# A change to a kernel

A Trainium2 kernel in raw Bass. Each change is traced through the code before it is run; then its result is given, and at the end why.

## The inputs

From the reference program:

~~~python
kernel_name = 'mk_sandwich_d1_jaxref_r4_703b8e'
_drawn_inputs = setup_inputs
def setup_inputs(seed: int=0):
    np.random.seed(seed)
    _w = jnp.asarray
    def _L0_attn_setup():
        import jax, jax.numpy as jnp
        import numpy as np
        B, L, D_MODEL, D_STATE = (8, 1024, 256, 64)
        key = jax.random.key(seed)
        k1, k2, k3, k4 = jax.random.split(key, 4)
        u = jax.random.normal(k1, (B, L, D_MODEL), dtype=jnp.float32)
        A_log = jnp.log(jnp.arange(1, D_STATE + 1, dtype=jnp.float32))
        D = jax.random.normal(k2, (D_MODEL,), dtype=jnp.float32)
        C_re = jax.random.normal(k3, (D_MODEL, D_STATE), dtype=jnp.float32)
        C_im = jax.random.normal(k4, (D_MODEL, D_STATE), dtype=jnp.float32)
        log_dt = jnp.log(jnp.full((D_MODEL,), 0.01, dtype=jnp.float32))
        return {'u': u, 'A_log': A_log, 'D': D, 'C_re': C_re, 'C_im': C_im, 'log_dt': log_dt}
    _L0_attn_in = _L0_attn_setup()
    def _L0_ffn_setup():
        import jax, jax.numpy as jnp
        import numpy as np
        E = 8
        K = 2
        DIM = 256
        DFF = 512
        def _moe(x, Wg, bg, w1, w2):
            B, S, D = x.shape
            t = x.reshape(-1, D)
            logits = t @ Wg.T + bg
            probs = jax.nn.softmax(logits, axis=-1)
            topw, topi = jax.lax.top_k(probs, K)
            topw = topw / jnp.sum(topw, axis=-1, keepdims=True)
            combine = jnp.sum(jax.nn.one_hot(topi, E, dtype=t.dtype) * topw[..., None], axis=1)
            def body(acc, packed):
                w1e, w2e, ce = packed
                h = t @ w1e.T
                gate, up = jnp.split(h, 2, axis=-1)
                a = jax.nn.silu(gate) * up
                o = a @ w2e.T
                return (acc + ce[:, None] * o, None)
            out, _ = jax.lax.scan(body, jnp.zeros_like(t), (w1, w2, combine.T))
            return out.reshape(B, S, D)
        key = jax.random.key(seed)
        ks = jax.random.split(key, 5)
        B, S = (4, 512)
        x = jax.random.normal(ks[0], (B, S, DIM), dtype=jnp.float32)
        Wg = jax.random.normal(ks[1], (E, DIM), dtype=jnp.float32) * 0.02
        bg = jax.random.normal(ks[2], (E,), dtype=jnp.float32) * 0.02
        w1 = jax.random.normal(ks[3], (E, DFF, DIM), dtype=jnp.float32) * 0.02
        w2 = jax.random.normal(ks[4], (E, DIM, DFF // 2), dtype=jnp.float32) * 0.02
        return {'x': x, 'Wg': Wg, 'bg': bg, 'w1': w1, 'w2': w2}
    _L0_ffn_in = _L0_ffn_setup()
    _d = {'L0_attn_u': _L0_attn_in['u'], 'L0_attn_A_log': _L0_attn_in['A_log'], 'L0_attn_D': _L0_attn_in['D'], 'L0_attn_C_re': _L0_attn_in['C_re'], 'L0_attn_C_im': _L0_attn_in['C_im'], 'L0_attn_log_dt': _L0_attn_in['log_dt'], 'L0_ffn_Wg': _L0_ffn_in['Wg'], 'L0_ffn_bg': _L0_ffn_in['bg'], 'L0_ffn_w1': _L0_ffn_in['w1'], 'L0_ffn_w2': _L0_ffn_in['w2']}
    _x0 = _d['L0_attn_u']
    _d['L0_attn_u'] = jax.random.normal(jax.random.fold_in(jax.random.key(seed), 1), (8, 2048, 256), dtype=_x0.dtype)
    del _x0
    return _d
def setup_inputs(seed=0):
    import zlib
    import numpy as np
    out = dict(_drawn_inputs(seed))
    spreads = {'L0_attn_log_dt': (-4.605170249938965, 0.2)}
    factors = {}
    for name, (base, spread) in spreads.items():
        noise = np.random.default_rng([zlib.crc32(name.encode()), seed]).standard_normal(out[name].shape)
        drawn = base * np.exp(spread * noise) if base else spread * noise
        out[name] = jnp.asarray(drawn.astype(out[name].dtype))
    for name, factor in factors.items():
        out[name] = (out[name] * factor).astype(out[name].dtype)
    return out
~~~

## The kernel

This version passes the check below. Parts that the changes do not touch are left out, as marked.

~~~python
from contextlib import ExitStack
import numpy as np
import concourse.bass as bass
from concourse import mybir
F32 = mybir.dt.float32
I32 = mybir.dt.int32
ALU = mybir.AluOpType
ACT = mybir.ActivationFunctionType
AX = mybir.AxisListType
PE, SP = mybir.EngineType.PE, mybir.EngineType.SP
P = 128
B, L, C = 8, 2048, 256
NS = 64
E, K2 = 8, 2
DFF = 512
HF = DFF // 2
CH = L // P
NT = B * CH
KC = C // P
GB = 4
NG = NT // GB
PARTS = 4
GP = NG // PARTS
TP = NT // PARTS
CAPT = TP + 1
CAPR = CAPT * P
MT = TP * K2 + E
MP = MT // 2
SG = 8
NSG = C // SG
PR = SG // 2
NQ = 16
EPS = 1e-5
class Steps:
    def __init__(self, engine, sem, per, at, done=0):
        self.engine, self.sem, self.per, self.at, self.done = engine, sem, per, at, done
    def __call__(self, instruction):
        instruction.then_inc(self.sem, 1)
        self.done += 1
    def wait(self):
        self.engine.wait_ge(self.sem, self.at * self.per + self.done)
    def end(self):
        assert self.done == self.per, (self.done, self.per)
def ssm_moe_block(nc, u, A_log, D, C_re, log_dt, Wg, bg, w1, w2, out):
    ctx = ExitStack()
    with ctx:
        def sem(name):
            return ctx.enter_context(nc.semaphore(name))
        def sems(name, n=2):
            return [sem(f"{name}{i}") for i in range(n)]
        def region(name, words, dt=F32):
            return ctx.enter_context(nc.sbuf_tensor(name, [P, words], dt))
        class Carve:
            def __init__(self, base, size):
                self.base, self.size, self.at = base, size, 0
            def take(self, *shape):
                n = int(np.prod(shape))
                v = self.base[:, self.at:self.at + n]
                self.at += n
                assert self.at <= self.size, (self.at, self.size)
                names = " ".join(f"d{i}" for i in range(len(shape)))
                if len(shape) == 1:
                    return v
                return v.rearrange(f"p ({names}) -> p {names}", **{f"d{i}": s for i, s in enumerate(shape)})
            def two(self, *shape):
                return [self.take(*shape), self.take(*shape)]
        def scratch(name, shape):
            return nc.dram_tensor(name, shape, F32, kind="Internal").ap()
# ... lines 69 to 77 left out
        PSZ = C * TP
        hid = region("hid", PARTS * PSZ)
        H = hid[:, :].rearrange("p (q c t) -> p q c t", q=PARTS, c=C)
# ... lines 81 to 84 left out
        small = Carve(region("small", 3720), 3720)
        ident = small.take(P)
        before = small.take(P)
# ... lines 88 to 99 left out
        norm4 = [[small.take(GB) for _ in range(4)] for _ in range(4)]
# ... lines 101 to 157 left out
        fb = Carve(hid[:, PSZ:2 * PSZ], PSZ)
        fx = fb.two(GB, C)
        gat = fb.two(K2, GB, C)
        pro = Carve(wide, 2 * SG * P)
        wrow1 = pro.take(DFF // P, C)
# ... lines 163 to 173 left out
        banks = ctx.enter_context(nc.psum_tensor("banks", [P, 8 * 512], F32))
        def bank(i, n=1):
            return banks[:, 512 * i:512 * (i + n)]
# ... lines 177 to 198 left out
        s_toep, s_arg, s_exp, s_coef = sems("s_toep"), sems("s_arg"), sems("s_exp"), sems("s_coef")
        s_in, s_state, s_out, s_copied = sems("s_in"), sems("s_state"), sems("s_out"), sems("s_copied")
        weights_in, tabs_ready = sem("weights_in"), sem("tabs_ready")
        b_x, b_saved, b_pre, b_rstd, b_y = sems("b_x"), sems("b_saved"), sems("b_pre"), sems("b_rstd"), sems("b_y")
        b_dve, b_eg = sems("b_dve"), sems("b_eg")
        b_tp, b_tT, b_lt, b_rank, b_sent = sems("b_tp"), sems("b_tT"), sems("b_lt"), sems("b_rank"), sems("b_sent")
        q_dve, q_padded = sem("q_dve"), sem("q_padded")
        m_in, m_xp, m_xT, m_h, m_gate, m_a = (
            sems("m_in"), sems("m_xp"), sems("m_xT"), sems("m_h"), sems("m_gate"), sems("m_a"))
        m_ap, m_aT, m_o, m_oc, m_out = sems("m_ap"), sems("m_aT"), sems("m_o"), sems("m_oc"), sems("m_out")
        f_x, f_idx, f_got, f_dve, f_scale, f_z, f_saved = (
            sems("f_x"), sems("f_idx"), sems("f_got"), sems("f_dve"), sems("f_scale"), sems("f_z"), sems("f_saved"))
        def apart(engine):
            engine.sem_inc(passed, 1)
        CONSTS = 20
        TABLES = 6
        K_STEPS = 3
        A_DVE = 11
        B_PRE = 25
        B_DVE = 31
        Q_DVE = 22
        F_DVE = 20
        B_VAR1, B_BIAS, B_SUM = 10, 11, 15
        B_ROWS, B_LG, B_GAP, B_SEEN, B_RUN, B_IDX = 4, 5, 13, 19, 23, 28
        F_SUM, F_VAR, F_BIAS = 8, 18, 19
        ROUNDS = NG // 4
        K_ROUNDS = ROUNDS // 2
        K_HALF = K_ROUNDS // 2
        GU = GP // 2
        MU = MP // 2
        SENT = 16 * K2 * GB
        CY = 8
        NCY = GP // 2
        def after(engine, sem_, value):
            if not (isinstance(value, int) and value == 0):
                engine.wait_ge(sem_, value)
        def loop(engine, count, body):
            body(0)
            with engine.Fori(0, count - 1) as i:
                body(i + 1)
        def cycles(engine, cycle, m, b, f):
            first = m == 0 or b == 0 or f == 0
            if first:
                cycle(0, m, b, f, False)
            with engine.Fori(0, NCY - 1 - first) as i:
                cycle(i + 1 if first else i, m, b, f, False)
            cycle(NCY - 1, m, b, f, True)
        def following(i, b, last):
            return (b, i + 1) if not last else (b + 1, 0) if b + 1 < PARTS else None
        class Pair:
            def __init__(self, p, i, c):
                self.p, self.s, self.u, self.j = p, c % 2, MU * p + CY // 2 * i + c // 2, CY * i + c
        block = ctx.enter_context(nc.Block())
        @block.sync
        def _(sp):
# ... lines 254 to 262 left out
            def w_load(n):
                after(sp, w_psum, n)
                for v, w in ((wrow1, w1), (wrow2, w2)):
                    sp.dma_start(v, w.rearrange("e (j p) k -> p e j k", p=P)[:, bass.ds(n, 1)].rearrange("p o j k -> p (o j) k")).then_inc(w_loaded, 16)
            def w_store(n):
                sp.wait_ge(w_copied, 2 * n + 2)
                for v, w in ((wst1, w1_dram), (wst2, w2_dram)):
                    sp.dma_start(w[:, :, bass.ds(n, 1), :].rearrange("p k o n -> p k (o n)"), v).then_inc(w_stored, 16)
            def a_round(n, first=False, last=False):
                for s in range(4):
                    after(sp, a_done[s], n)
                    sp.dma_start(slots[:, s], u_rows[:, bass.ds(4 * GB * n + GB * s, GB), :]).then_inc(a_loaded[s], 16)
                if not first:
                    w_store(n - 1)
                if not last:
                    w_load(n + 1)
# ... lines 279 to 284 left out
            def b_load(n, s):
                after(sp, b_saved[s], 16 * n)
                if not isinstance(n, int):
                    apart(sp)
                after(sp, b_dve[s], B_DVE * (n - 1) + B_ROWS if not isinstance(n, int) or n else 0)
                sp.dma_start(slots[:, s], u_rows[:, bass.ds(2 * GB * n + GB * s, GB), :]).then_inc(b_x[s], 16)
            def b_save(n, s):
                sp.wait_ge(b_pre[s], B_PRE * n + B_SUM)
                sp.dma_start(x2_rows[:, bass.ds(2 * GB * n + GB * s, GB), :], slots[:, s]).then_inc(b_saved[s], 16)
# ... lines 294 to 307 left out
            def m_load(pair, tiles):
                after(sp, m_xp[pair.s], pair.u)
                if not isinstance(pair.u, int):
                    apart(sp)
                lists = list_dram[pair.p].rearrange("(n r) c -> n r c", r=P)
                for t, at in enumerate(tiles):
                    sp.dma_start(xin[pair.s][:, t, :], lists[bass.ds(at, 1)].rearrange("o r c -> r (o c)")).then_inc(m_in[pair.s], 16)
            def two_pairs(p, i, c):
                v = nc.values_load_multi_w_load_instructions(in_tile[0:1, p, bass.ds(2 * CY * i + 2 * c, 4)], engines=(SP,),
                                                             min_val=0, max_val=E * CAPT - 1)[1]
                return {c: v[0:2], c + 1: v[2:4]}
            def m_first(p):
                sp.wait_ge(q_dve, Q_DVE * p + 2)
                sp.wait_ge(tabs_ready, 3)
                for e in range(0, E, 4):
                    ends_at = nc.values_load_multi_w_load_instructions(idx_pad[0:1, e:e + 4], engines=(SP,), min_val=0, max_val=E * CAPR - P)[1]
                    for at in ends_at:
                        sp.dma_start(list_dram[p][bass.ds(at, P), :], zero_row).then_inc(q_padded, 16)
                sp.wait_ge(q_dve, Q_DVE * (p + 1))
                sp.wait_ge(q_padded, 16 * E * (p + 1))
                for s in range(2):
                    sp.wait_ge(b_sent[s], SENT * GU * (p + 1))
                tiles = two_pairs(p, 0, 0)
                tiles.update(two_pairs(p, 0, 2))
                for c in range(4):
                    m_load(Pair(p, 0, c), tiles[c])
            def f_store(n, s):
                sp.wait_ge(f_dve[s], F_DVE * (n + 1))
                sp.dma_start(out_rows[:, bass.ds(2 * GB * n + GB * s, GB), :], fx[s]).then_inc(f_saved[s], 16)
            def f_load(n, s):
                after(sp, f_saved[s], 16 * n)
                if not isinstance(n, int):
                    apart(sp)
                sp.wait_ge(b_saved[s], 16 * (n + 1))
                sp.dma_start(fx[s], x2_rows[:, bass.ds(2 * GB * n + GB * s, GB), :]).then_inc(f_x[s], 16)
            def cycle(i, m, b, f, last):
                tiles = {}
                ahead = b is not None and following(i, b, last) is not None
                if m is None and b is not None:
                    for s in range(2):
                        b_load(GU * b + i + 1, s)
                        b_save(GU * b + i + s, 1 - s)
                    return
                for k in range(CY):
                    if m is not None:
                        if k % 2 == 0:
                            tiles.update(two_pairs(m, i, k + 4))
                        m_load(Pair(m, i, k + 4), tiles[k + 4])
                    if ahead and k == 1:
                        for s in range(2):
                            b_load(GU * b + i + 1, s)
                    if f is not None and k == 2 and not (f == 0 and isinstance(i, int) and i == 0):
                        f_store(GU * f + i - 1, 1)
                    if f is not None and k == 3:
                        for s in range(2):
                            f_load(GU * f + i, s)
                    if ahead and k in (5, 6):
                        b_save(GU * b + i + 1, k - 5)
                    if f is not None and k == 7:
                        f_store(GU * f + i, 0)
# ... lines 368 to 379 left out
        def _(pool):
            st = Steps(pool, const_ready, CONSTS, 0)
            for v, x in ((ident, 0.0), (before, 1.0), (ones, 1.0), (decay_mask, 1.0), (minus_half, -0.5), (e_base, float(np.e)),
                         (scan_keep, 1.0), (cz, 0.0), (e1[0], 0.0), (e1[1], 0.0)):
# ... lines 384 to 396 left out
            def exponents(g, s, sem_):
                pool.tensor_tensor(arg[s], wd[:, bass.ds(PR * g, PR)].unsqueeze(2).broadcast_to([P, PR, P + 1]),
                                   iota_l.unsqueeze(1).broadcast_to([P, PR, P + 1]), ALU.mult).then_inc(sem_, 1)
            def power(of, sem_):
                pool.tensor_tensor(of[2], of[0], minus_half, ALU.pow).then_inc(sem_, 1)
            def a_round(n, with_k):
                for s in range(4):
                    if with_k:
                        for d in range(2):
                            after(pool, k_exp[d], 4 * n + s)
                            exponents(8 * n + 2 * s + d, d, k_arg[d])
                    pool.wait_ge(a_dve[s], A_DVE * n + A_DVE - 1)
                    power(norm4[s], a_scale[s])
            pool.wait_ge(table_ready, TABLES)
            a_round(0, True)
# ... lines 412 to 417 left out
            def s_exponents(n):
                for s in range(2):
                    after(pool, s_exp[s], 2 * n)
                    pool.tensor_tensor(
                        vrow[s], dt_row[:, bass.ds(2 * SG * n + SG * s, SG)].rearrange("p (q m) -> p q m", m=2).unsqueeze(3).broadcast_to([P, PR, 2, NS]),
                        a_row.unsqueeze(1).unsqueeze(1).broadcast_to([P, PR, 2, NS]), ALU.mult).then_inc(s_arg[s], 1)
                    exponents(2 * n + s, s, s_arg[s])
            loop(pool, NSG // 2, s_exponents)
            def send(n, s):
                pool.wait_ge(b_dve[s], B_DVE * n + B_IDX)
                if not isinstance(n, int):
                    apart(pool)
                for k in range(K2):
                    for t in range(GB):
                        pool.indirect_dma_start(list_dram[send.part], bass.IndirectOffsetOnAxis(idx[s][:, k, t:t + 1], 0),
                                                slots[:, 2 + s, t, :], None).then_inc(b_sent[s], 16)
            def gather(n, s):
                after(pool, f_dve[s], F_DVE * n)
                pool.wait_ge(f_idx[s], n + 1)
                if not isinstance(n, int):
                    apart(pool)
                for k in range(K2):
                    for t in range(GB):
                        pool.indirect_dma_start(gat[s][:, k, t, :], None, eo_dram[gather.part],
                                                bass.IndirectOffsetOnAxis(idx_f[s][:, k, t:t + 1], 0)).then_inc(f_got[s], 16)
            def make_constants():
                pool.memset(zero_row, 0.0).then_inc(tabs_ready, 1)
                pool.iota(tile_no, [[1, MT]], base=0, channel_multiplier=0, allow_small_or_imprecise_dtypes=True).then_inc(tabs_ready, 1)
                pool.iota(steps_k, [[P, TP]], base=0, channel_multiplier=0, allow_small_or_imprecise_dtypes=True).then_inc(tabs_ready, 1)
            def y_power(n, s):
                pool.wait_ge(b_pre[s], B_PRE * n + B_VAR1)
                power(norm4[s], b_rstd[s])
            def x_power(n, s):
                pool.wait_ge(b_pre[s], B_PRE * n + B_PRE)
                power(norm8[s], b_rstd[s])
            def share_power(n, s):
                pool.wait_ge(b_dve[s], B_DVE * n + B_GAP)
                pool.tensor_tensor(eg[s], e_base, gap[s], ALU.pow).then_inc(b_eg[s], 1)
            def o_power(n, s):
                pool.wait_ge(f_dve[s], F_DVE * n + F_VAR)
                power(norm4[2 + s], f_scale[s])
            def cycle(i, m, b, f, last):
                ahead = b is not None and following(i, b, last) is not None
                if m is None and b is not None:
                    nb, send.part = GU * b + i, b
                    for s in range(2):
                        y_power(nb + 1, s)
                        x_power(nb + s, 1 - s)
                        if s == 0 and last:
                            make_constants()
                        share_power(nb, s)
                        send(nb, s)
                    return
                if m is None:
                    nf, gather.part = GU * f + i, f
                    for s in range(2):
                        o_power(nf, s)
                        if not last:
                            gather(nf + 1, s)
                    return
                if b is not None:
                    nb, send.part = GU * b + i, b
                    for s in range(2):
                        if ahead:
                            y_power(nb + 1, s)
                        share_power(nb, s)
                if f is not None:
                    nf, gather.part = GU * f + i, f
                    o_power(nf, 0)
                if b is not None:
                    for s in range(2):
                        send(nb, s)
                        if ahead:
                            x_power(nb + 1, s)
                if f is not None:
                    o_power(nf, 1)
                    if not last:
                        for s in range(2):
                            gather(nf + 1, s)
            def first_gather(f):
                for s in range(2):
                    pool.wait_ge(m_out[s], 16 * MU * (f + 1))
                gather.part = f
                for s in range(2):
                    gather(GU * f, s)
# ... lines 503 to 516 left out
        def _(act):
# ... lines 518 to 522 left out
            def store_blocks(q):
                h, first = divmod(C // NQ * q, P)
                act.wait_ge(k_ready, K_STEPS * (h + 1))
                v = k_pad[first:first + C // NQ, h, P - 1:2 * P - 1]
                skew = bass.AP(v.tensor, v.offset, [v.ap[0], [-1, P], [1, P]])
                act.dma_start(toep_dram[C // NQ * q:C // NQ * q + C // NQ], skew).then_inc(t_stored, 16)
            def a_round(p, i, with_k):
                n = GP // 4 * p + i
                for s in range(4):
                    if with_k:
                        for d in range(2):
                            act.wait_ge(k_arg[d], 4 * n + s + 1)
                            after(act, k_mm[d], 4 * n + s)
                            act.activation(e2[d], arg[d], ACT.Exp, scale=-1.0).then_inc(k_exp[d], 1)
                    act.wait_ge(a_dve[s], A_DVE * (n + 1))
                    for t in range(GB):
                        last = act.activation(H[:, p, :, bass.ds(4 * GB * i + GB * s + t, 1)].rearrange("p c o -> p (c o)"),
                                              slots[:, s, t, :], ACT.Identity,
                                              scale=norm4[s][2][:, t:t + 1], bias=norm4[s][3][:, t:t + 1])
                    last.then_inc(a_done[s], 1)
                    if 0 <= 4 * (n - K_HALF) + s < NQ:
# ... lines 544 to 548 left out
            def s_powers(n, s):
                act.wait_ge(s_arg[s], 2 * n + 1)
                after(act, s_in[s], n)
                act.activation(e1[s].rearrange("p q (h n) -> p q h n", h=3)[:, :, 0:3:2, :], vrow[s], ACT.Exp,
                               scale=rev_pos).then_inc(s_exp[s], 1)
                act.wait_ge(s_arg[s], 2 * n + 2)
                after(act, s_coef[s], 2 * n)
                act.activation(e2[s], arg[s], ACT.Exp, scale=-1.0).then_inc(s_exp[s], 1)
            def s_copy(n, s):
                act.wait_ge(s_out[s], n + 1)
                for m in range(2):
                    last = act.activation(
                        H[:, :, bass.ds(2 * SG * n + SG * s, SG), :].rearrange("p q (c m) t -> p m c q t", m=2)[:, m],
                        yp[s][:, m].rearrange("p c (q t) -> p c q t", q=PARTS), ACT.Copy)
                last.then_inc(s_copied[s], 1)
            s_powers(0, 0)
            s_powers(0, 1)
            def s_step(n):
                for s in range(2):
                    s_powers(n + 1, s)
                    s_copy(n, s)
# ... lines 570 to 574 left out
            def b_apply(n, s):
                act.wait_ge(b_x[s], 16 * (n + 1))
                act.wait_ge(b_pre[s], B_PRE * n + B_BIAS)
                for t in range(GB):
                    last = act.activation(slots[:, s, t, :], slots[:, s, t, :], ACT.Identity, bias=norm4[s][3][:, t:t + 1])
                last.then_inc(b_y[s], 1)
            def b_copy(n, s):
                after(act, b_lt[1 - s], n + s)
                for h in range(2):
                    act.wait_ge(b_tp[s], 2 * n + h + 1)
                    act.activation(tTs[h], tp[h], ACT.Copy).then_inc(b_tT[s], 1)
            def m_xcopy(pair):
                act.wait_ge(m_xp[pair.s], pair.u + 1)
                after(act, m_h[pair.s], pair.u)
                act.activation(xT[pair.s], px, ACT.Copy).then_inc(m_xT[pair.s], 1)
            def m_silu(pair):
                act.wait_ge(m_h[pair.s], pair.u + 1)
                after(act, m_a[pair.s], pair.u)
                act.activation(gate[pair.s], ph[pair.s][:, :, 0:HF], ACT.Silu).then_inc(m_gate[pair.s], 1)
            def m_ocopy(pair):
                act.wait_ge(m_o[pair.s], pair.u + 1)
                after(act, m_out[pair.s], 16 * pair.u)
                act.activation(o_b[pair.s], po, ACT.Copy).then_inc(m_oc[pair.s], 1)
                act.wait_ge(m_oc[pair.s], pair.u + 1)
                eouts = eo_dram[pair.p].rearrange("(j t r) c -> r j t c", t=2, r=P)
                act.dma_start(eouts[:, bass.ds(pair.j, 1)].rearrange("r o t c -> r (o t) c"), o_b[pair.s]).then_inc(m_out[pair.s], 16)
            def f_apply(n, s):
                act.wait_ge(f_dve[s], F_DVE * n + F_BIAS)
                for t in range(GB):
                    last = act.activation(gat[s][:, 1, t, :], gat[s][:, 0, t, :], ACT.Identity,
                                          scale=norm4[2 + s][2][:, t:t + 1], bias=norm4[2 + s][3][:, t:t + 1])
                last.then_inc(f_z[s], 1)
            def cycle(i, m, b, f, last):
                ahead = b is not None and following(i, b, last) is not None
                if m is None and b is not None:
                    for s in range(2):
                        b_copy(GU * b + i, s)
                        b_apply(GU * b + i + 1, s)
                    return
                for k in range(CY):
                    if m is not None:
                        m_silu(Pair(m, i, k + 2))
                        m_xcopy(Pair(m, i, k + 4))
                        m_ocopy(Pair(m, i, k))
                    if b is not None and k in (0, 1):
                        b_copy(GU * b + i, k)
                    if ahead and k in (2, 3):
                        b_apply(GU * b + i + 1, k - 2)
                    if f is not None and k in (5, 7):
                        f_apply(GU * f + i, (k - 5) // 2)
            for s in range(2):
                b_apply(0, s)
# ... lines 627 to 650 left out
        def _(dve):
            def moments(st, tiles, s, w, of):
                for t in range(GB):
                    st(dve.bn_stats(stats[w][s][:, t, :], tiles(t)))
                st.wait()
                apart(dve)
                for t in range(GB):
                    st(dve.bn_aggr(mv[w][s][:, t, :], stats[w][s][:, t, :]))
                st.wait()
                st(dve.tensor_scalar(of[0], mv[w][s][:, :, 1], EPS, None, ALU.add))
                st(dve.tensor_scalar(of[1], mv[w][s][:, :, 0], -1.0, None, ALU.mult))
            dve.wait_ge(exp_ready, 1)
            dve.wait_ge(const_ready, CONSTS)
            st = Steps(dve, table_ready, TABLES, 0)
            pairs = dt_row.rearrange("p (q m) -> p q m", m=2)
            for m in range(2):
                rows = slice(NS * m, NS * m + NS)
                st(dve.tensor_scalar(wd[rows, :], pairs[rows, :, m], a_col[rows, :], None, ALU.mult))
            dve.wait_ge(ct_psum, 1)
            st(dve.tensor_copy(ct, ct_p))
# ... lines 671 to 675 left out
            st.end()
            def bias(st, of):
                st(dve.tensor_tensor(of[3], of[1], of[2], ALU.mult))
            def a_round(n):
                def a_moments(s):
                    dve.wait_ge(a_loaded[s], 16 * (n + 1))
                    moments(Steps(dve, a_dve[s], A_DVE, n), lambda t: slots[:, s, t, :], s % 2, s // 2, norm4[s])
                def a_bias(s):
                    st = Steps(dve, a_dve[s], A_DVE, n, A_DVE - 1)
                    dve.wait_ge(a_scale[s], n + 1)
                    st.wait()
                    bias(st, norm4[s])
                    st.end()
                a_moments(0)
# ... lines 690 to 701 left out
            def k_turn(h):
                for d in range(2):
                    dve.wait_ge(k_mm[d], NSG // 4 * (h + 1))
                st = Steps(dve, k_ready, K_STEPS, h)
                dve.tensor_copy(k_rows[:, P * h:P * h + P], kt_p[h]).then_inc(k_row, 1)
                st(dve.memset(k_pad[:, h, :], 0.0))
                st.wait()
                dve.wait_ge(k_tr, h + 1)
                st(dve.tensor_copy(k_pad[:, h, P - 1:2 * P - 1], kr_p[:, h, :]))
                st.wait()
                st(dve.tensor_tensor(k_pad[:, h, P - 1:P], k_pad[:, h, P - 1:P], d_col[:, h:h + 1], ALU.add))
                st.end()
# ... lines 714 to 723 left out
            def s_states(n):
                for s in range(2):
                    dve.wait_ge(s_exp[s], 2 * n + 2)
                    after(dve, s_out[s], n)
                    dve.tensor_tensor(e2c[s], e2[s][:, :, 1:P + 1],
                                      ct[:, bass.ds(2 * PR * n + PR * s, PR)].unsqueeze(2).broadcast_to([P, PR, P]),
                                      ALU.mult).then_inc(s_coef[s], 1)
                    dve.tensor_tensor(decay[s].rearrange("p (q t) -> p q t", q=PR), decay_mask.unsqueeze(1).broadcast_to([P, PR, NT]),
                                      e2[s][:, :, P:P + 1].broadcast_to([P, PR, NT]), ALU.mult).then_inc(s_coef[s], 1)
                    dve.wait_ge(s_in[s], n + 1)
                    dve.wait_ge(s_coef[s], 2 * n + 2)
                    dve.tensor_tensor_scan(state[s].rearrange("p q t -> p (q t)"), decay[s], xp[s].rearrange("p q t -> p (q t)"),
                                           0.0, ALU.mult, ALU.add).then_inc(s_state[s], 1)
            loop(dve, NSG // 2, s_states)
            def bt(v):
                return v.unsqueeze(2).broadcast_to([P, GB, E])
            def be(v):
                return v.unsqueeze(1).broadcast_to([P, GB, E])
            def scan_out(p, i, s, t):
                return H[:, p, :, bass.ds(2 * GB * i + GB * s + t, 1)].rearrange("p c o -> p (c o)")
            def b_moments(p, i, s):
                n = GU * p + i
                after(dve, b_y[s], n)
                if not isinstance(n, int):
                    apart(dve)
                st = Steps(dve, b_pre[s], B_PRE, n)
                moments(st, lambda t: scan_out(p, i, s, t), s, 0, norm4[s])
                assert st.done == B_VAR1
            def b_bias(n, s):
                st = Steps(dve, b_pre[s], B_PRE, n, B_VAR1)
                dve.wait_ge(b_rstd[s], 2 * n + 1)
                st.wait()
                bias(st, norm4[s])
                assert st.done == B_BIAS
# ... lines 758 to 770 left out
            def b_rows(n, s):
                st = Steps(dve, b_dve[s], B_DVE, n)
                x, rows = slots[:, s], slots[:, 2 + s]
                after(dve, b_sent[s], SENT * n)
                dve.wait_ge(b_rstd[s], 2 * n + 2)
                dve.wait_ge(b_pre[s], B_PRE * (n + 1))
                for t in range(GB):
                    st(dve.tensor_scalar(rows[:, t, :], x[:, t, :], norm8[s][1][:, t:t + 1], norm8[s][2][:, t:t + 1], ALU.add, ALU.mult))
                assert st.done == B_ROWS
# ... lines 780 to 813 left out
            def b_places(n, s):
# ... lines 815 to 821 left out
                st.wait()
                st(dve.tensor_tensor(pos[s], pos[s], be(rank_base[s]), ALU.add))
                st(dve.tensor_tensor(run, rp[s][:, E:2 * E], run, ALU.add))
                assert st.done == B_RUN
                st.wait()
                st(dve.tensor_tensor(tmp[s], oh1[s], pos[s], ALU.mult))
                st(dve.tensor_tensor(tmp2[s], oh2[s], pos[s], ALU.mult))
                st.wait()
                st(dve.tensor_reduce(slot_tab[:, 0, bass.ds(at, GB)], tmp[s], AX.X, ALU.add))
                st(dve.tensor_reduce(slot_tab[:, 1, bass.ds(at, GB)], tmp2[s], AX.X, ALU.add))
                st.wait()
                after(dve, b_sent[s], SENT * n)
                st(dve.tensor_scalar(idx[s], slot_tab[:, :, bass.ds(at, GB)], 0.0, None, ALU.add))
                assert st.done == B_IDX
            def b_shares(n, s):
                st = Steps(dve, b_dve[s], B_DVE, n, B_IDX)
                at = 2 * GB * n + GB * s
                dve.wait_ge(b_eg[s], n + 1)
                st(dve.tensor_scalar(wsum[s], eg[s], 1.0, None, ALU.add))
                st.wait()
                st(dve.reciprocal(w_tab[:, 0, bass.ds(at, GB)], wsum[s]))
                st.wait()
                st(dve.tensor_tensor(w_tab[:, 1, bass.ds(at, GB)], w_tab[:, 0, bass.ds(at, GB)], eg[s], ALU.mult))
                st.end()
                st.wait()
            def tile_table(p):
                st = Steps(dve, q_dve, Q_DVE, p)
                if p:
                    dve.wait_ge(q_padded, 16 * E * p)
                st(dve.tensor_tensor(counts, run, cap_base, ALU.subtract))
                st(dve.tensor_scalar(idx_pad, run, part_no, None, ALU.add))
                st.wait()
                st(dve.tensor_tensor(over, counts.unsqueeze(2).broadcast_to([P, E, TP]), steps_k.unsqueeze(1).broadcast_to([P, E, TP]), ALU.is_gt))
                st.wait()
                st(dve.tensor_reduce(ntile, over, AX.X, ALU.add))
                st.wait()
                st(dve.tensor_tensor_scan(ends, ones[:, 0:E], ntile, 0.0, ALU.mult, ALU.add))
                st.wait()
                st(dve.tensor_tensor(starts, ends, ntile, ALU.subtract))
                st(dve.tensor_scalar(last_t, ends[:, E - 1:E], -1.0, None, ALU.add))
                st.wait()
                st(dve.tensor_scalar(t_at, tile_no, last_t, None, ALU.min))
                st(dve.scalar_tensor_tensor(delta, starts, float(P), cap_base, ALU.mult, ALU.subtract))
                st.wait()
                st(dve.tensor_tensor(g_e, t_at.unsqueeze(2).broadcast_to([P, MT, E - 1]), ends[:, 0:E - 1].unsqueeze(1).broadcast_to([P, MT, E - 1]), ALU.is_ge))
                st.wait()
                st(dve.tensor_reduce(e_of, g_e, AX.X, ALU.add))
                st.wait()
                st(dve.tensor_tensor(g_e, g_e, ends[:, 0:E - 1].unsqueeze(1).broadcast_to([P, MT, E - 1]), ALU.mult))
                st.wait()
                st(dve.tensor_reduce(st_of, g_e, AX.X, ALU.max))
# ... lines 873 to 876 left out
                st.wait()
                st(dve.scalar_tensor_tensor(in_tile[:, p, :], e_of, float(CAPT), t_at, ALU.mult, ALU.add))
                st(dve.tensor_copy(tile_e[:, p, :], e_of))
                of_part = slot_tab[:, :, TP * p:TP * p + TP]
# ... lines 881 to 883 left out
                st.wait()
                st(dve.tensor_tensor(steps, steps, step_d[:, 1:E].unsqueeze(1).unsqueeze(1).broadcast_to([P, K2, TP, E - 1]), ALU.mult))
                st.wait()
                st(dve.tensor_reduce(shift, steps, AX.X, ALU.add))
                st.wait()
                st(dve.tensor_tensor(slot_tab_i[:, :, TP * p:TP * p + TP], of_part, shift, ALU.add))
                st.end()
                st.wait()
            def m_mul(pair):
                dve.wait_ge(m_gate[pair.s], pair.u + 1)
                after(dve, m_ap[pair.s], pair.u)
                dve.tensor_tensor(act_b[pair.s], gate[pair.s], ph[pair.s][:, :, HF:DFF], ALU.mult).then_inc(m_a[pair.s], 1)
            def m_acopy(pair):
                dve.wait_ge(m_ap[pair.s], pair.u + 1)
                after(dve, m_o[pair.s], pair.u)
                dve.tensor_copy(aT[pair.s], pa).then_inc(m_aT[pair.s], 1)
            def f_places(n, s):
                after(dve, f_got[s], SENT * n)
                if not isinstance(n, int):
                    apart(dve)
                dve.tensor_copy(idx_f[s], slot_tab_i[:, :, bass.ds(2 * GB * n + GB * s, GB)]).then_inc(f_idx[s], 1)
            def f_sum(n, s):
                st = Steps(dve, f_dve[s], F_DVE, n)
                at = 2 * GB * n + GB * s
                dve.wait_ge(f_got[s], SENT * (n + 1))
                for t in range(GB):
                    st(dve.tensor_scalar(gat[s][:, 0, t, :], gat[s][:, 0, t, :], w_tab[:, 0, bass.ds(at + t, 1)], None, ALU.mult))
                st.wait()
                for t in range(GB):
                    st(dve.scalar_tensor_tensor(gat[s][:, 0, t, :], gat[s][:, 1, t, :], w_tab[:, 1, bass.ds(at + t, 1)],
                                                gat[s][:, 0, t, :], ALU.mult, ALU.add))
                assert st.done == F_SUM
            def f_moments(n, s):
                st = Steps(dve, f_dve[s], F_DVE, n, F_SUM)
                st.wait()
                moments(st, lambda t: gat[s][:, 0, t, :], s, 2, norm4[2 + s])
                assert st.done == F_VAR
            def f_bias(n, s):
                st = Steps(dve, f_dve[s], F_DVE, n, F_VAR)
                dve.wait_ge(f_scale[s], n + 1)
                st.wait()
                bias(st, norm4[2 + s])
                assert st.done == F_BIAS
            def f_add(n, s):
                st = Steps(dve, f_dve[s], F_DVE, n, F_BIAS)
                dve.wait_ge(f_x[s], 16 * (n + 1))
                dve.wait_ge(f_z[s], n + 1)
                st(dve.tensor_tensor(fx[s], fx[s], gat[s][:, 1], ALU.add))
                st.end()
            def cycle(i, m, b, f, last):
                nb = GU * b + i if b is not None else None
                nf = GU * f + i if f is not None else None
                to = following(i, b, last) if b is not None else None
                if m is None and b is not None:
                    for s, other in ((0, (b, i)), (1, to)):
                        b_rows(nb, s)
                        b_moments(*to, s)
                        b_sum(*other, 1 - s)
                        b_choose(nb, s)
                        b_bias(nb + 1, s)
                        b_places(nb, s)
                        b_shares(nb, s)
                    return
                if m is None:
                    for s in range(2):
                        f_sum(nf, s)
                        f_moments(nf, s)
                        if not last:
                            f_places(nf + 1, s)
                        f_bias(nf, s)
                        f_add(nf, s)
                    return
                for k in range(CY):
                    if f is not None and k == 7:
                        f_bias(nf, 1)
                    if m is not None:
                        m_acopy(Pair(m, i, k + 1))
                        m_mul(Pair(m, i, k + 2))
                    if b is not None:
                        if k == 0:
                            b_rows(nb, 0)
                            b_rows(nb, 1)
                        elif k in (1, 2):
                            b_choose(nb, k - 1)
                        elif k == 3:
                            b_places(nb, 0)
                            b_places(nb, 1)
                        elif k == 4:
                            b_shares(nb, 0)
                            b_shares(nb, 1)
                    if to:
                        if k in (0, 1):
                            b_moments(*to, k)
                        elif k in (2, 3):
                            b_bias(nb + 1, k - 2)
                        elif k in (4, 5):
                            b_sum(*to, k - 4)
                    if f is not None:
                        if k == 2:
                            f_sum(nf, 0)
                        elif k == 3:
                            f_moments(nf, 0)
                        elif k == 4:
                            f_bias(nf, 0)
                        elif k == 5:
                            f_sum(nf, 1)
                            if not last:
                                f_places(nf + 1, 0)
                                f_places(nf + 1, 1)
                        elif k == 6:
                            f_moments(nf, 1)
                            f_add(nf, 0)
                        elif k == 7:
                            f_add(nf, 1)
            for s in range(2):
                dve.wait_ge(s_copied[s], NSG // 2)
            for s in range(2):
                b_moments(0, 0, s)
            for s in range(2):
                b_bias(0, s)
            b_sum(0, 0, 0)
            cycles(dve, cycle, None, 0, None)
            b_sum(1, 0, 1)
            dve.wait_ge(tabs_ready, 3)
            tile_table(0)
            for p in range(PARTS):
                pairs = [Pair(p, 0, c) for c in range(MP)]
                if p == 0:
                    m_mul(pairs[0])
                m_acopy(pairs[0])
                m_mul(pairs[1])
                if p:
                    for s in range(2):
                        f_places(GU * (p - 1), s)
                cycles(dve, cycle, p, p + 1 if p + 1 < PARTS else None, p - 1 if p else None)
# ... lines 1019 to 1038 left out
            def w_transpose(n):
                pe.wait_ge(w_loaded, 32 * (n + 1))
                after(pe, w_copied, 2 * n)
                for k in range(KC):
                    for j in range(DFF // P):
                        pe.transpose(wp1[:, k, P * j:P * j + P], wrow1[:, j, P * k:P * k + P], ident)
                    for j in range(C // P):
                        last = pe.transpose(wp2[:, k, P * j:P * j + P], wrow2[:, j, P * k:P * k + P], ident)
                last.then_inc(w_psum, 1)
            def k_sums(n):
                for s in range(4):
                    for d in range(2):
                        g = 8 * n + 2 * s + d
                        h, col = divmod(SG * g, P)
                        pe.wait_ge(k_exp[d], 4 * n + s + 1)
                        for q in range(PR):
                            last = pe.matmul(kt_p[h][:, col + 2 * q:col + 2 * q + 2], e2[d][:, q, 0:P], cz[:, PR * g + q, :], start=True, stop=True)
                        last.then_inc(k_mm[d], 1)
# ... lines 1057 to 1069 left out
            def channel(m):
                return H[:, :, bass.ds(m, 1), :].rearrange("p q o t -> p q (o t)")
            def s_inputs(n, s):
                pe.wait_ge(s_exp[s], 2 * n + 1)
                after(pe, s_state[s], n)
                for q in range(PR):
                    for m in range(2):
                        last = pe.matmul(xp[s][:, q, :].rearrange("p (q t) -> p q t", q=PARTS), e1[s][:, q, NS * m:NS * m + P],
                                         channel(2 * SG * n + SG * s + 2 * q + m), start=(m == 0), stop=(m == 1))
                last.then_inc(s_in[s], 1)
# ... lines 1080 to 1094 left out
            def s_step(n):
                s_inputs(n, 1)
                s_outputs(n, 0)
                s_inputs(n + 1, 0)
                s_outputs(n, 1)
# ... lines 1100 to 1105 left out
            def b_transpose(n, s, over):
                pe.wait_ge(b_dve[s], B_DVE * n + B_ROWS)
                for h in range(2):
                    if over is None:
                        after(pe, b_tT[1 - s], 2 * (n + s))
                    else:
                        pe.wait_ge((m_xT, m_aT)[h][over[h].s], over[h].u + 1)
                    for t in range(2):
                        for k in range(KC):
                            last = pe.transpose(tp[h][:, t, k, :], slots[:, 2 + s, 2 * h + t, P * k:P * k + P], ident)
                    last.then_inc(b_tp[s], 1)
            def b_logits(n, s, alone):
                if s == 1:
                    pe.wait_ge(b_dve[0], B_DVE * n + (B_RUN if alone else B_LG))
                elif not isinstance(n, int) or n:
                    pe.wait_ge(b_dve[1], B_DVE * (n - 1) + B_RUN)
                for t in range(GB):
                    if t % 2 == 0:
                        pe.wait_ge(b_tT[s], 2 * n + t // 2 + 1)
                    for k in range(KC):
                        last = pe.matmul(lp[s][:, t, :], tTs[t // 2][:, t % 2, k, :], wgT[:, k, :], start=(k == 0), stop=(k == KC - 1))
                last.then_inc(b_lt[s], 1)
            def b_ranks(n, of):
                for s in of:
                    pe.wait_ge(b_dve[s], B_DVE * n + B_SEEN)
                for s in of:
                    for v, w in ((before, 0), (ones, 1)):
                        last = pe.matmul(rp[s][:, E * w:E * w + E], v, seen[s].rearrange("p (e t) -> p e t", e=E)[:, :, GB - 1],
                                         start=True, stop=True)
                    last.then_inc(b_rank[s], 1)
            def two_pairs(p, i, c):
                v = nc.values_load_multi_w_load_instructions(tile_e[0:1, p, bass.ds(2 * CY * i + 2 * c, 4)], engines=(PE,),
                                                             min_val=0, max_val=E - 1)[1]
                return {c: v[0:2], c + 1: v[2:4]}
            def m_xtr(pair):
                pe.wait_ge(m_in[pair.s], 32 * (pair.u + 1))
                after(pe, m_xT[1 - pair.s], pair.u + pair.s)
                for t in range(2):
                    for k in range(KC):
                        last = pe.transpose(px[:, t, k, :], xin[pair.s][:, t, P * k:P * k + P], ident)
                last.then_inc(m_xp[pair.s], 1)
            def m_up(pair, experts):
                pe.wait_ge(m_xT[pair.s], pair.u + 1)
                after(pe, m_a[pair.s], pair.u)
                for t, e in enumerate(experts):
                    for k in range(KC):
                        last = pe.matmul(ph[pair.s][:, t, :], xT[pair.s][:, t, k, :], W1[:, k, bass.ds(e, 1), :].rearrange("p o n -> p (o n)"),
                                         start=(k == 0), stop=(k == KC - 1))
                last.then_inc(m_h[pair.s], 1)
            def m_atr(pair):
                pe.wait_ge(m_a[pair.s], pair.u + 1)
                after(pe, m_aT[1 - pair.s], pair.u + pair.s)
                for t in range(2):
                    for k in range(KC):
                        last = pe.transpose(pa[:, t, k, :], act_b[pair.s][:, t, P * k:P * k + P], ident)
                last.then_inc(m_ap[pair.s], 1)
            def m_down(pair, experts):
                pe.wait_ge(m_aT[pair.s], pair.u + 1)
                after(pe, m_oc[1 - pair.s], pair.u + pair.s)
                for t, e in enumerate(experts):
                    for k in range(KC):
                        last = pe.matmul(po[:, t, :], aT[pair.s][:, t, k, :], W2[:, k, bass.ds(e, 1), :].rearrange("p o n -> p (o n)"),
                                         start=(k == 0), stop=(k == KC - 1))
                last.then_inc(m_o[pair.s], 1)
            def cycle(i, m, b, f, last):
                nb = GU * b + i if b is not None else None
                of = {}
                if m is None:
                    for s in range(2):
                        b_transpose(nb, s, None)
                        b_logits(nb, s, True)
                        b_ranks(nb, (s,))
                    return
                for k in range(CY):
                    if m is not None:
                        if k == 0:
                            of.update(two_pairs(m, i, 0))
                        if k % 2 == 0:
                            of.update(two_pairs(m, i, k + 2))
                        m_up(Pair(m, i, k + 2), of[k + 2])
                        if b is not None and k in (1, 2):
                            pe.wait_ge(b_tT[k - 1], 2 * nb + 2)
                        m_atr(Pair(m, i, k + 1))
                    if b is not None and k in (1, 2):
                        b_logits(nb, k - 1, False)
                    if m is not None:
                        m_xtr(Pair(m, i, k + 4))
                        m_down(Pair(m, i, k), of[k])
                    if b is not None and k in (0, 1):
                        b_transpose(nb, k, None if m is None else (Pair(m, i, k + 4), Pair(m, i, k + 1)))
                    if b is not None and k == 2:
                        b_ranks(nb, (1, 0))
# ... lines 1198 to 1228 left out
_INS = ["L0_attn_u", "L0_attn_A_log", "L0_attn_D", "L0_attn_C_re", "L0_attn_log_dt",
        "L0_ffn_Wg", "L0_ffn_bg", "L0_ffn_w1", "L0_ffn_w2"]
_OUTS = [((B, L, C), "float32")]
def kernel(**inputs):
# ... lines 1233 to 1236 left out
    for name in _INS:
        a = np.ascontiguousarray(inputs[name])
        arrays[f"in_{name}_dram"] = a
        args.append(nc.dram_tensor(f"in_{name}_dram", a.shape, mybir.dt.from_np(a.dtype), kind="ExternalInput").ap())
    for i, (shape, dtype) in enumerate(_OUTS):
        args.append(nc.dram_tensor(f"out_{i}_dram", shape, mybir.dt.from_np(np.dtype(dtype)), kind="ExternalOutput").ap())
# ... lines 1243 to 1246 left out
~~~

## The check

Each version is built for the chip and then run in the instruction-level simulator with its race detector on. The run must end, and the outputs must be finite and agree with the reference within bounds. A version can fail by a data race, a semaphore race, a deadlock, NaN or inf, wrong values, a read of memory that it has not written, or a refusal by the build. The simulator fills memory that was never written with NaN and refuses most reads of bytes that still belong to an earlier tile.

## Change 1, to the kernel above

~~~diff
--- before.py
+++ after.py
@@ -217,10 +217,10 @@
         B_PRE = 25
         B_DVE = 31
         Q_DVE = 22
-        F_DVE = 20
+        F_DVE = 23
         B_VAR1, B_BIAS, B_SUM = 10, 11, 15
         B_ROWS, B_LG, B_GAP, B_SEEN, B_RUN, B_IDX = 4, 5, 13, 19, 23, 28
-        F_SUM, F_VAR, F_BIAS = 8, 18, 19
+        F_SUM, F_VAR = 8, 18
         ROUNDS = NG // 4
         K_ROUNDS = ROUNDS // 2
         K_HALF = K_ROUNDS // 2
@@ -332,7 +332,7 @@
                 for c in range(4):
                     m_load(Pair(p, 0, c), tiles[c])
             def f_store(n, s):
-                sp.wait_ge(f_dve[s], F_DVE * (n + 1))
+                sp.wait_ge(f_z[s], n + 1)
                 sp.dma_start(out_rows[:, bass.ds(2 * GB * n + GB * s, GB), :], fx[s]).then_inc(f_saved[s], 16)
             def f_load(n, s):
                 after(sp, f_saved[s], 16 * n)
@@ -599,10 +599,9 @@
                 eouts = eo_dram[pair.p].rearrange("(j t r) c -> r j t c", t=2, r=P)
                 act.dma_start(eouts[:, bass.ds(pair.j, 1)].rearrange("r o t c -> r (o t) c"), o_b[pair.s]).then_inc(m_out[pair.s], 16)
             def f_apply(n, s):
-                act.wait_ge(f_dve[s], F_DVE * n + F_BIAS)
+                act.wait_ge(f_dve[s], F_DVE * (n + 1))
                 for t in range(GB):
-                    last = act.activation(gat[s][:, 1, t, :], gat[s][:, 0, t, :], ACT.Identity,
-                                          scale=norm4[2 + s][2][:, t:t + 1], bias=norm4[2 + s][3][:, t:t + 1])
+                    last = act.activation(fx[s][:, t, :], fx[s][:, t, :], ACT.Identity, bias=norm4[2 + s][3][:, t:t + 1])
                 last.then_inc(f_z[s], 1)
             def cycle(i, m, b, f, last):
                 ahead = b is not None and following(i, b, last) is not None
@@ -918,17 +917,14 @@
                 st.wait()
                 moments(st, lambda t: gat[s][:, 0, t, :], s, 2, norm4[2 + s])
                 assert st.done == F_VAR
-            def f_bias(n, s):
+            def f_scaled(n, s):
                 st = Steps(dve, f_dve[s], F_DVE, n, F_VAR)
                 dve.wait_ge(f_scale[s], n + 1)
                 st.wait()
                 bias(st, norm4[2 + s])
-                assert st.done == F_BIAS
-            def f_add(n, s):
-                st = Steps(dve, f_dve[s], F_DVE, n, F_BIAS)
                 dve.wait_ge(f_x[s], 16 * (n + 1))
-                dve.wait_ge(f_z[s], n + 1)
-                st(dve.tensor_tensor(fx[s], fx[s], gat[s][:, 1], ALU.add))
+                for t in range(GB):
+                    st(dve.scalar_tensor_tensor(fx[s][:, t, :], gat[s][:, 0, t, :], norm4[2 + s][2][:, t:t + 1], fx[s][:, t, :], ALU.mult, ALU.add))
                 st.end()
             def cycle(i, m, b, f, last):
                 nb = GU * b + i if b is not None else None
@@ -950,12 +946,11 @@
                         f_moments(nf, s)
                         if not last:
                             f_places(nf + 1, s)
-                        f_bias(nf, s)
-                        f_add(nf, s)
+                        f_scaled(nf, s)
                     return
                 for k in range(CY):
                     if f is not None and k == 7:
-                        f_bias(nf, 1)
+                        f_scaled(nf, 1)
                     if m is not None:
                         m_acopy(Pair(m, i, k + 1))
                         m_mul(Pair(m, i, k + 2))
@@ -984,7 +979,7 @@
                         elif k == 3:
                             f_moments(nf, 0)
                         elif k == 4:
-                            f_bias(nf, 0)
+                            f_scaled(nf, 0)
                         elif k == 5:
                             f_sum(nf, 1)
                             if not last:
@@ -992,9 +987,6 @@
                                 f_places(nf + 1, 1)
                         elif k == 6:
                             f_moments(nf, 1)
-                            f_add(nf, 0)
-                        elif k == 7:
-                            f_add(nf, 1)
             for s in range(2):
                 dve.wait_ge(s_copied[s], NSG // 2)
             for s in range(2):
~~~

### Trace

1. Diff, in order.
 - `F_DVE = 23`, and `F_BIAS` goes: the step count of `f_dve[s]`.
 - `f_store` waits on `f_z[s]` at n+1 instead of `f_dve[s]`; it sends `fx[s]` out.
 - `f_apply` waits for `F_DVE * (n + 1)` and works in place on `fx[s]`, with bias `norm4[2 + s][3]` and no scale.
 - `f_bias` and `f_add` merge into `f_scaled`: bias product, `f_x` wait, four `scalar_tensor_tensor` into `fx[s]`. The DVE wait on `f_z[s]` disappears.
 - The tail branch and the k = 4 and k = 7 slots call `f_scaled`; the `f_add` calls at k = 6 and 7 go.

2. Count. `F_SUM` is 8 (4 multiplies and 4 adds). `moments` adds 4 + 4 + 2 = 10, giving 18. The bias is step 19 and the four new instructions reach 23, so `st.end()` holds. The visible uses of the removed `F_BIAS` are all removed too.

3. Arithmetic. `norm4[2+s][1]` is -mean, `[2]` is rstd and `[3]` is their product. DVE makes gat·rstd + x in `fx`, and ACT then adds -mean·rstd. The sum equals the old one up to rounding.

4. Operands of the new instruction: `gat[s][:, 0, t, :]` is [P, C], the scalar is a [P,1] column, `fx[s][:, t, :]` is [P, C], all fp32 in SBUF from partition 0. The Trainium skill on the Vector engine lets a [P,1] operand be a per-partition scalar. The form equals the one already in `f_sum`. Nothing here would be refused.

5. First reads. `gat[s][:, 0]` is written by `f_sum` and covered by `st.wait()` at 18. `norm4[2+s][2]` comes from Pool, covered by `dve.wait_ge(f_scale[s], n + 1)`. `fx[s]` comes from the load, covered by `dve.wait_ge(f_x[s], 16 * (n + 1))`. The four new instructions touch different t slices and none reads the bias just made. ACT reads the bias and `fx` only after 23(n+1). No stale read.

6. Is `fx` safe in the other direction? Load n waits `f_saved[s]` at 16n, made by store n-1, which waits `f_z[s]` at n, made by the last of the four activations. ACT is strict FIFO, so that increment stands for all four. The `f_x` wait then holds DVE's next `fx` write. Closed.

7. `gat` reuse. `gather(n+1, s)` waits `f_dve[s]` at 23(n+1), by which time all reads of `gat[s]` for n are complete. ACT no longer touches `gat`, so losing `f_z` there costs nothing. Pool's next `power` into `norm4[2+s][2]` waits 23(n+1)+18, past the DVE readers. Closed.

8. Deadlock question: DVE now waits for `f_x` at k = 4 and at the head of k = 7. SP issues both loads at k = 3, after `f_store(GU * f + i - 1, 1)` at k = 2. That store needs ACT's k = 7 of the cycle before, which needs only DVE's k = 7 head of that cycle. ACT's k = 5 needs DVE's k = 4, and ACT's k = 7 needs `f_scaled(nf, 1)`, which precedes DVE's k = 7 matrix work. SP's own waits before k = 3 rest on earlier PE and DVE work. For n = 0 nothing is waited on through `f_saved`. No cycle found.

9. What else did `dve.wait_ge(f_z[s], n + 1)` protect? It held DVE until ACT had read `norm4[2 + s][3]` for round n. Now `f_scaled(n+1, s)` rewrites that column by `bias(st, norm4[2 + s])`, which sits before the `f_x` wait. Which line orders ACT's bias read of n before that write?

10. Phases with m (f = 0, 1, 2). ACT runs `f_apply(n, 0)` at k = 5 and `f_apply(n, 1)` at k = 7, then `m_silu` of the next cycle. Before the next `f_scaled(n+1, 0)` at k = 4, DVE has passed `dve.wait_ge(m_gate[pair.s], pair.u + 1)` for pairs of that next cycle. ACT's FIFO puts those behind both applies. For s = 1, at k = 7, the gates through k = 6 do the same. Ordered there.

11. Last phase, f = 3 with m and b None. GP = 8, NCY = 4, GU = 4, so n = 12 to 15. The calls that start it are in left-out lines, but each engine's printed `cycle` has the f-only path. DVE's order is: sum, moments, places, scaled for s = 0, then for s = 1. No gate wait remains.

12. s = 1, from n = 12 to 13. Before `bias(13, 1)`, DVE passed `f_scaled(13, 0)`, which waited for `f_x[0]` of 13. SP issued that load after `f_store(12, 1)`, which waited `f_z[1]` at 13. So ACT's read of `norm4[3][3]` for 12 is done. Ordered, through SP's program order.

13. s = 0, the same trip. Waits DVE passes before `bias(13, 0)`, besides its own `st.wait()` steps:
 - `f_x[1]` of 12: that load was issued at SP's k = 3 of cycle 12, after `f_store(11, 1)` but before `f_store(12, 0)` at k = 7. It proves `f_z[1]` at 12, the apply of 11, not the apply of 12.
 - `f_got[0]` of 13: Pool's gather waits only on `f_dve[0]` at 23·13 and `f_idx`, both made by DVE.
 - `f_scale[0]` and `f_scale[1]`: Pool's `o_power` waits only on `f_dve`.
 - `f_got` in `f_places`: DMAs from the same gathers.
 - `apart(dve)`: an increment, not a wait.
 None descends from `f_apply(12, 0)`. The wait on `f_x[0]` of 13, which would descend from it through `f_store(12, 0)`, stands after the bias write.

14. So in the tail ACT's read of `norm4[2][3]` for n = 12 and DVE's write for n = 13 touch the same bytes with no path between them; likewise 13 to 14 and 14 to 15. In time DVE has a whole s = 1 turn plus a sum and moments between them, so the value would usually be right. A detector of unordered accesses needs no actual overlap.

15. Weighing: count, operands, `fx`, `gat` and liveness all close. The one open pair is the bias column `norm4[2][3]` in the last phase, whose guard was the removed `f_z` wait. The forecast is a data race reported in the f-only phase; wrong values are unlikely given the distance in time. The remaining chance of passing lies in the detector judging by time rather than by order.

Verdict before the run: it fails with a data race (chance of passing: 20 in 100).

### Result

The version failed with a data race.

~~~text
RaceCondition: Single-core race (core 0)
WRITE(small) without proper synchronization with prior op READ(small) which is Activation instruction #1172, but this WRITE is only synchronized with Activation instructions through #1170.
Prior Instruction I-7989 : ACT Activation wait:S[f_dve0]>=R[Activation_tmp_7986] out=[dt.float32@hid_set+8192:[[32768, 128], [1, 256]]] in=[dt.float32@hid_set+8192:[[32768, 128], [1, 256]], dt.float32@small_set+1725:[[3720, 128], [1, 1]], 1, 0] func=ActivationFunctionType.Identity 
Current Instruction I-13111 : DVE TensorTensor wait:S[f_dve0]>=R[DVE_tmp_13108] out=[dt.float32@small_set+1725:[[3720, 128], [1, 4]]] in=[dt.float32@small_set+1717:[[3720, 128], [1, 4]], dt.float32@small_set+1721:[[3720, 128], [1, 4]]] op=AluOpType.mult  update:S[f_dve0]++1
~~~

## Trying a fix

Steps 13 and 14 found this. ACT's #1172 (I-7989) reads bias column `small_set+1725`, `norm4[2][3]` at t = 0; DVE's `bias` product I-13111 rewrites it, synchronized only through #1170. The rewrite must wait for the previous round's `f_z[s]`.

~~~diff
--- before.py
+++ after.py
@@ -921,4 +921,5 @@
                 st = Steps(dve, f_dve[s], F_DVE, n, F_VAR)
                 dve.wait_ge(f_scale[s], n + 1)
+                after(dve, f_z[s], n)
                 st.wait()
                 bias(st, norm4[2 + s])
~~~

Count n of `f_z[s]` stands for every activation of round n-1, so the bias write follows its last readers. Those activations need only `f_dve[s]` at 23n, already reached, so no cycle arises; the next `f_z[s]` increment needs DVE steps after the wait. No step count changes. The remaining risk is a second race that the first one hid, or the waits of the left-out endings; both look small. Chance of passing: 90 in 100.

The patched version passed the check.

The run confirms that ordering the bias write behind ACT's read removes the reported race and lets the whole check pass; the patched version was not run on a chip. The patch cures the fault. "need only `f_dve[s]` at 23n" is false while `m` is set: ACT first passes waits in `m_silu`, `m_xcopy` and `m_ocopy`. The new wait still closes no cycle there, because DVE has by then passed `m_gate` waits that descend from the same apply, as step 10 found. In the last phase DVE's bias may no longer run ahead of the previous apply. Pool's `o_power` could take the wait instead, untried.

## Why change 1 failed

The deciding rule, from the code and the run: a write to bytes that another engine reads earlier in the program's intent needs a wait, direct or through other engines, that descends from that read. The original `f_add` supplied one in `dve.wait_ge(f_z[s], n + 1)`. The Trainium skill's architecture page calls unsynchronised access by engines a real hazard, so a late ACT on a chip could take the next round's bias.

The trace in hindsight. Steps 9 and 13 decided it: the first asked what the deleted `f_z` wait had protected, the second listed DVE's waits before the s = 0 bias write and found none from `f_apply(12, 0)`.

Step 8 is false in "which needs only DVE's k = 7 head of that cycle": while `m` is set, ACT's k = 7 first runs `m_silu`, `m_xcopy` and `m_ocopy`, with waits on `m_h`, `m_xp`, `m_o` and `m_out`.

Step 11 assumed left-out call lines for the last phase. Its "each engine's printed `cycle` has the f-only path" is false for PE: its `if m is None:` branch runs only `b` work, and PE has no `f` work; the trace does not rest on that.

The result settles the doubt in step 15, whether the detector judges by order. The message names no round. The register waits on both instructions fit cycles that run inside `Fori`, in the last phase rounds 12 to 14, and not a write in round 15, whose cycle is called with Python numbers.

To carry over. When a change removes a cross-engine wait, list every buffer it guarded, small per-round columns included, and check for each that a surviving wait, direct or through other engines, orders its last use before the next write, also in the tail phase where other work no longer supplies one.
